# A change to a kernel

A Trainium2 kernel in raw Bass. Each change is traced through the code before it is run; then its result is given, and at the end why.

## The inputs

From the reference program:

~~~python
kernel_name = 'mk_xattn_ffn_d1_seqx_r4_21e250'
~~~

The reference program's inputs, by name, type and shape:

~~~text
x: float32 [16, 256, 256]
ctx_768: float32 [16, 77, 192]
L0_xattn_Wq: float32 [256, 1024]
L0_xattn_Wk: float32 [192, 1024]
L0_xattn_Wv: float32 [192, 1024]
L0_xattn_Wo: float32 [1024, 256]
L0_xattn_bo: float32 [256]
L0_xattn_q_down: float32 [256, 32]
L0_xattn_q_up: float32 [32, 1024]
L0_xattn_q_alpha: float32 [1]
L0_xattn_k_down: float32 [192, 32]
L0_xattn_k_up: float32 [32, 1024]
L0_xattn_k_alpha: float32 [1]
L0_xattn_v_down: float32 [192, 32]
L0_xattn_v_up: float32 [32, 1024]
L0_xattn_v_alpha: float32 [1]
L0_xattn_o_down: float32 [1024, 32]
L0_xattn_o_up: float32 [32, 256]
L0_xattn_o_alpha: float32 [1]
L0_xattn_Wk_ipa: float32 [192, 1024]
L0_xattn_Wv_ipa: float32 [192, 1024]
L0_ffn_gate_w: float32 [256, 8]
L0_ffn_w1: float32 [8, 256, 512]
L0_ffn_w2: float32 [8, 512, 256]
~~~

## The kernel

This version passes the check below. Parts that the changes do not touch are left out, as marked.

~~~python
from contextlib import ExitStack
import concourse.bass as bass
from concourse import mybir
F32 = mybir.dt.float32
F16 = mybir.dt.float16
U32 = mybir.dt.uint32
I32 = mybir.dt.int32
ALU = mybir.AluOpType
ACT = mybir.ActivationFunctionType
AX = mybir.AxisListType.X
P = 128
BATCH, SEQ, DM = 16, 256, 256
HEADS, DH = 16, 64
ID = HEADS * DH
CD, CTX, IPA = 192, 77, 4
ORG = CTX - IPA
RANK = 32
EXPERTS, DFF = 8, 512
PAIRS = HEADS // 2
KD = DM // P
CDR = CD - P
TILES = BATCH * SEQ // P
TPB = SEQ // P
KEYS = HEADS * CTX
WSCALE = 64.0
PSCALE = 64.0
LN_EPS = 1e-5
# ... lines 28 to 39 left out
def build(nc, x, ctx_t, wq, wk, wv, wo, bo, q_down_t, q_up, q_alpha, k_down_t, k_up, k_alpha,
          v_down_t, v_up, v_alpha, o_down_t, o_up, o_alpha, wk_ipa, wv_ipa, gate_w, ffn_w, out):
    stack = ExitStack()
    with stack:
        def sb(name, shape, dt):
            return stack.enter_context(nc.sbuf_tensor(name, shape, dt))
        def sem(name):
            return stack.enter_context(nc.semaphore(name))
        x_sb = sb("x_sb", [P, TILES, DM], F32)
        ffnw = sb("ffnw", [P, 2, 2 * EXPERTS, FW], F16)
        wq_s = sb("wq_s", [P, 2, KD, ID], F16)
        wk_s = sb("wk_s", [P, 2, KD, ID], F16)
# ... lines 52 to 58 left out
        xn = sb("xn", [P, TPB, DM], F32)
        xt_s = sb("xt_s", [P, 2, KD, SEQ], F16)
        prob = sb("prob", [P, TPB, KEYS], F32)
        pt_s = sb("pt_s", [P, 2, HEADS, SEQ], F16)
        ot_s = sb("ot_s", [P, 2, PAIRS, SEQ], F16)
        wstage = sb("wstage", [P, FW], F32)
        bo_sb = sb("bo_sb", [P, DM], F32)
        gate_f = sb("gate_f", [P, KD, EXPERTS], F32)
        ident = sb("ident", [P, P], F32)
# ... lines 68 to 89 left out
        downs = {"q": lora[:, 3328:3584], "k": lora[:, 3584:3776], "v": lora[:, 3776:3968],
                 "o": lora[:, 3968:4992]}
# ... lines 92 to 97 stand in the diff
        ones = sb("ones", [P, P], F16)
        ln2 = sb("ln2", [P, TPB, 2], F32)
        ln2_s = sb("ln2_s", [P, 3, TPB], F32)
        st2 = sb("st2", [P, TPB, 6], F32)
        x2n = xn
        x2t = sb("x2t", [P, KD, SEQ], F32)
# ... lines 104 to 116 left out
        next_row = sb("next_row", [P, EXPERTS], F32)
# ... lines 118 to 129 left out
        ps = stack.enter_context(nc.psum_tensor("ps", [P, 8, 512], F32))
        ps_s, ps_a, ps_b = ps[:, 0:3, :], ps[:, 3:6, :], ps[:, 6:8, :]
# ... lines 132 to 146 left out
        w_split = sem("w_split")
# ... lines 148 to 160 left out
        xt_mm = sem("xt_mm")
        xt_hi = sem("xt_hi")
        xt_split = sem("xt_split")
        q_mm = sem("q_mm")
        q_hi = sem("q_hi")
        q_split = sem("q_split")
        k_mm = sem("k_mm")
        k_hi = sem("k_hi")
        k_split = sem("k_split")
# ... lines 170 to 172 left out
        v_split = sem("v_split")
        vipa_in = sem("vipa_in")
        s_mm = sem("s_mm")
        s_copied = sem("s_copied")
# ... lines 177 to 184 left out
        pt_split = sem("pt_split")
        pv_mm = sem("pv_mm")
        ot_hi = sem("ot_hi")
        ot_split = sem("ot_split")
# ... lines 189 to 197 left out
        ag2_done = sem("ag2_done")
        var2 = sem("var2")
        rstd2 = sem("rstd2")
        x2n_done = sem("x2n_done")
# ... lines 202 to 205 left out
        x2_copied = sem("x2_copied")
# ... lines 207 to 214 left out
        slots = sem("slots")
# ... lines 216 to 232 left out
        consts2 = sem("consts2")
# ... lines 234 to 256 left out
        y_sb = pt_s[:].rearrange("p a h n -> p (a h n)").bitcast(F32)[:, 0:UNROLL * SUB * DM].rearrange(
            "p (s c n) -> p s c n", s=UNROLL, c=SUB)
        xn_flat = xn[:].rearrange("p t d -> p (t d)")
# ... lines 260 to 263 left out
        past_n = x2t[:].rearrange("p k n -> p (k n)")[:, 0:NT * EXPERTS].rearrange("p (t e) -> p t e", t=NT)
        pad_rows = wstage[:].bitcast(I32)[:, 0:SUB * ROW // 2].rearrange("p (c n) -> p c n", c=SUB)
        earlier = wstage[:, 576:576 + NT + NT % 2]
        new_expert = wstage[0:1, 640:640 + NT]
# ... lines 268 to 282 stand in the diff
        def landed(t):
            return 16 * SUB * (t // 2) + 16 * SUB
# ... lines 285 to 319 left out
        def ffn_pool(pool):
            pool.wait_ge(acc_in, 16 * BATCH)
            pool.wait_ge(tab_done, 2)
            def step(t, j):
# ... lines 324 to 333 left out
                pool.tensor_tensor(hold_p[:, 1:2], zero8[:, 0:1], zero8[:, 1:2], ALU.add).then_inc(held, 1)
                for c in range(SUB):
                    pool.indirect_dma_start(
                        out_rows, bass.IndirectOffsetOnAxis(ap=token_of[:, j % UNROLL, c:c + 1], axis=0),
                        y_sb[:, j % UNROLL, c, :], None, bounds_check=TOKENS - 1, oob_is_err=False,
                        compute_op=ALU.add).then_inc(added[p], 16)
# ... lines 340 to 396 left out
        def ffn_act(act):
            def hidden(t, j):
                for half in (0, 1):
# ... lines 400 to 402 left out
                    act.activation(h32[:, half, :], h_ps(j, half), ACT.Silu, scale=1 / WSCALE).then_inc(silu_done, 1)
# ... lines 404 to 406 left out
                    act.activation(hs[:, j % 2, 0, 2 * half:2 * half + 2, :].rearrange("p f n -> p (f n)"),
                                   h32[:, half, :], ACT.Copy).then_inc(h_hi, 1)
# ... lines 409 to 414 left out
        def ffn_dve(dve):
# ... lines 416 to 420 left out
            dve.tensor_copy(pads[:], next_row[0:1, :]).then_inc(tab_done, 1)
# ... lines 422 to 441 left out
            dve.scalar_tensor_tensor(out=adds_before, in0=new_expert, scalar=float(16 * SUB), in1=earlier[0:1, 0:NT],
                                     op0=ALU.mult, op1=ALU.add).then_inc(tab_done, 1)
# ... lines 444 to 448 left out
            def meta_in(t, j):
# ... lines 450 to 453 left out
                dve.scalar_tensor_tensor(out=wt[:, j % UNROLL, :], in0=meta[:, :, 1], scalar=e_of[:, bass.ds(t, 1)],
                                         in1=meta[:, :, 2], op0=ALU.is_equal, op1=ALU.mult).then_inc(wt_done, 1)
# ... lines 456 to 458 left out
            def low(t, j):
                for half in (0, 1):
                    dve.wait_ge(h_hi, 2 * t + half + 1)
                    dve.tensor_tensor(hs[:, j % 2, 1, 2 * half:2 * half + 2, :].rearrange("p f n -> p (f n)"),
                                      h32[:, half, :],
                                      hs[:, j % 2, 0, 2 * half:2 * half + 2, :].rearrange("p f n -> p (f n)"),
                                      ALU.subtract).then_inc(h_split, 1)
# ... lines 466 to 485 left out
        def _(sp):
# ... lines 487 to 492 left out
            def load_job(n):
                j, slot = jobs[n], n % SLOTS
                if n >= SLOTS:
                    sp.wait_ge(w_split, n - SLOTS + 1)
# ... lines 497 to 506 left out
            def load_x(c):
                sp.dma_start(x_sb[:, c * 8:c * 8 + 8, :], x_view[:, c * 8:c * 8 + 8, :]).then_inc(x_in[c], 16)
# ... lines 509 to 517 left out
            for kk, rows in enumerate((P, CDR)):
                sp.dma_start(cstage[kk][0:rows, 0:BATCH * CTX], ctx_t[kk * P:kk * P + rows, :]
                             ).then_inc(ctx_in[kk], 16)
# ... lines 521 to 523 left out
            sp.dma_start(bo_sb[:], bo.rearrange("(a n) -> a n", a=1).to_broadcast([P, DM])).then_inc(misc_in, 16)
            sp.dma_start(gate_f[:], gate_w.rearrange("(k p) e -> p k e", p=P)).then_inc(misc_in, 16)
# ... lines 526 to 531 left out
            sp.dma_start(v_s[ORG:CTX, :, :], vipa_dram[0]).then_inc(vipa_in, 16)
            def store_x1(b):
                sp.wait_ge(x1_done, b + 1)
                sp.dma_start(out_rows[bass.ds(b * SEQ, SEQ), :].rearrange("(t p) d -> p t d", p=P),
                             x_sb[:, bass.ds(b * TPB, TPB), :]).then_inc(acc_in, 16)
# ... lines 537 to 555 left out
        def _(pool):
            pool.memset(ident[:], 0.0).then_inc(consts, 1)
# ... lines 558 to 569 left out
            pool.memset(ident_h[:], 0.0).then_inc(consts2, 1)
            pool.memset(before[:], 0.0).then_inc(consts2, 1)
            pool.memset(ones[:], 1.0).then_inc(consts2, 1)
            pool.iota(next_row[:], [[REGION, EXPERTS]], base=0, channel_multiplier=0,
                      allow_small_or_imprecise_dtypes=True).then_inc(consts2, 1)
            pool.memset(zero8[:], 0.0).then_inc(consts2, 1)
            pool.iota(tok[:], [[P, TILES]], base=0, channel_multiplier=1).then_inc(consts2, 1)
            pool.iota(reg0[:], [[REGION, EXPERTS]], base=0, channel_multiplier=0,
                      allow_small_or_imprecise_dtypes=True).then_inc(consts2, 1)
            pool.iota(steps_of[:], [[RT, TOKENS // RT]], base=0, channel_multiplier=0,
                      allow_small_or_imprecise_dtypes=True).then_inc(consts2, 1)
            pool.iota(tnum[:], [[1, NT]], base=0, channel_multiplier=0,
                      allow_small_or_imprecise_dtypes=True).then_inc(consts2, 1)
            pool.wait_ge(consts2, 9)
            pool.affine_select(out=ident_h[:], in_=ident_h[:], compare_op=ALU.not_equal, fill=1.0, base=0,
                               pattern=[[-1, P]], channel_multiplier=1).then_inc(consts2, 1)
            pool.affine_select(out=before[:], in_=before[:], compare_op=ALU.is_ge, fill=1.0, base=0,
# ... lines 587 to 592 stand in the diff
                pool.wait_ge(w_hi, n + 1)
                for rows, lo, hi in job_parts(jobs[n]):
                    last = pool.tensor_tensor(dst_flat(jobs[n], 1)[0:rows, lo:hi], stage[slot][0:rows, lo:hi],
                                              dst_flat(jobs[n], 0)[0:rows, lo:hi], ALU.subtract)
# ... lines 597 to 599 left out
            def keys(t):
                v = prob[:, t, :].rearrange("p (h j) -> p h j", j=CTX)
                return [(v[:, :, 0:ORG], 0, ORG), (v[:, :, ORG:CTX], 1, IPA)]
            def shift(b, t):
                pool.wait_ge(mx_done, 2 * b + t + 1)
                for v, w, n in keys(t):
                    last = pool.tensor_tensor(v, v, mx[:, t, w, :].unsqueeze(2).to_broadcast([P, HEADS, n]),
                                              ALU.subtract)
                last.then_inc(shifted, 1)
            def normalise(b, t):
                pool.wait_ge(rc_done, 2 * b + t + 1)
                for v, w, n in keys(t):
                    last = pool.tensor_tensor(v, v, rc[:, t, w, :].unsqueeze(2).to_broadcast([P, HEADS, n]),
# ... lines 613 to 621 stand in the diff
            def router_gap(b):
                pool.wait_ge(top_done, b + 1)
                pool.tensor_tensor(gap[:], top[:, :, 1], top[:, :, 0], ALU.subtract).then_inc(gap_done, 1)
            def weigh_picks(b):
# ... lines 626 to 629 left out
                pool.tensor_tensor(w_sum[:], gap_exp[:], minus_one[:], ALU.subtract).then_inc(weigh, 1)
                pool.tensor_copy(meta[:, :, 1], top_i[:, :, 0])
                pool.tensor_copy(row[:, :, META:META + 8].bitcast(I32)[:, :, 0], tok[:, bass.ds(b * TPB, TPB)])
                pool.wait_ge(weigh, 3 * b + 1)
                pool.tensor_tensor(w_a[:], w_sum[:], minus_one[:], ALU.pow).then_inc(weigh, 1)
                pool.wait_ge(weigh, 3 * b + 2)
                pool.tensor_tensor(meta[:, :, 3], w_a[:], gap_exp[:], ALU.mult).then_inc(weigh, 1)
                pool.wait_ge(weigh, 3 * b + 3)
                pool.tensor_tensor(meta[:, :, 2], w_a[:], meta[:, :, 3], ALU.subtract).then_inc(row_meta, 1)
            def scatter(b):
                pool.wait_ge(slots, b + 2)
                pool.wait_ge(row_meta, b + 1)
                pool.wait_ge(row_lo, b + 2)
                pool.tensor_tensor(hold_p[:, 0:1], zero8[:, 0:1], zero8[:, 1:2], ALU.add)
                scatter_pick(0)
            def scatter_pick(pick):
                for t in range(TPB):
                    pool.indirect_dma_start(
# ... lines 648 to 653 stand in the diff
                    rstd_2(b - 1)
                normalise(b, 1)
                if not first:
                    row_low(b - 1)
                pool.wait_ge(xn_done, b + 1)
                xb = x_sb[:, bass.ds(b * TPB, TPB), :]
                pool.tensor_tensor(xb, xb, bo_sb[:].unsqueeze(1).to_broadcast([P, TPB, DM]), ALU.add
                                   ).then_inc(bo_added, 1)
                if not first:
                    router_gap(b - 1)
                pool.wait_ge(fw_hi, b + 1)
                fw = [ffnw[:, part, bass.ds(b, 1), :].rearrange("p e n -> p (e n)") for part in (0, 1)]
                pool.tensor_tensor(fw[1], wstage[:], fw[0], ALU.subtract).then_inc(fw_split, 1)
# ... lines 667 to 678 stand in the diff
            body(BATCH - 1, False, True)
            pool.wait_ge(fw_split, BATCH)
# ... lines 681 to 693 left out
        def ipa_k_hi(act):
            act.wait_ge(ipa_mm, 1)
            act.activation(kipa_s[:, 0].rearrange("p m b i -> p (m b i)"), ps_s[:, 0, :], ACT.Copy,
                           scale=1 / WSCALE).then_inc(ipa_hi, 1)
        def ipa_v_hi(act):
            act.wait_ge(ipa_mm, 2)
            act.activation(vipa_s[:, 0, :], ps_s[0:BATCH * IPA, 1:3, :].rearrange("p c n -> p (c n)"), ACT.Copy,
                           scale=1 / WSCALE).then_inc(ipa_hi, 1)
        @block.scalar
        def _(act):
            def split_job(n):
# ... lines 705 to 709 left out
                scale = WSCALE
                if n in POOL_JOBS:
                    for rows, lo, hi in job_parts(j):
                        last = act.activation(stage[slot][0:rows, lo:hi], stage[slot][0:rows, lo:hi], ACT.Copy,
                                              scale=WSCALE)
                    last.then_inc(w_scaled, 1)
                    act.wait_ge(w_scaled, POOL_JOBS.index(n) + 1)
                    scale = 1.0
                for rows, lo, hi in job_parts(j):
                    last = act.activation(dst_flat(j, 0)[0:rows, lo:hi], stage[slot][0:rows, lo:hi], ACT.Copy,
                                          scale=scale)
                last.then_inc(w_hi, 1)
            def hi_of(dst, src, scale, ready, n, done):
                act.wait_ge(ready, n)
                act.activation(dst, src, ACT.Copy, scale=scale).then_inc(done, 1)
            def normalise_x(b):
                for t in range(TPB):
                    tile = b * TPB + t
                    last = act.activation(
                        xn[:, t, :], x_sb[:, bass.ds(tile, 1), :].rearrange("p t d -> p (t d)"), ACT.Identity,
# ... lines 730 to 743 stand in the diff
                last = act.activation(k_s[:, :, :, ORG:CTX].rearrange("p a m j -> p (a m) j"),
                                      kipa_s[:, :, :, bass.ds(b, 1), :].rearrange("p a m b j -> p (a m) (b j)"),
                                      ACT.Copy)
                last.then_inc(kipa_put, 1)
            def v(b, k):
                hi_of(v_s[0:ORG, 0, k * 512:k * 512 + 512], values_bank(k)[0:ORG, :], 1 / WSCALE, v_mm,
                      2 * b + k + 1, v_hi)
            def copy_scores(b, t):
                act.wait_ge(s_mm, 2 * b + t + 1)
                heads = prob[:, t, :].rearrange("p (c m two j) -> p two c m j", c=2, m=4, two=2)
                for half in (0, 1):
                    last = act.activation(heads[:, half],
                                          ps[:, 2 * half:2 * half + 2, 0:4 * CTX].rearrange("p c (m j) -> p c m j",
                                                                                            m=4), ACT.Copy)
                last.then_inc(s_copied, 1)
            def exp(b, t):
                act.wait_ge(shifted, 2 * b + t + 1)
                act.activation(prob[:, t, :], prob[:, t, :], ACT.Exp, scale=DH ** -0.5).then_inc(exp_done, 1)
            def pt(b, k):
                t, h = k // 4, HPB * (k % 4)
                hi_of(pt_s[0:CTX, 0, h:h + HPB, t * P:t * P + P],
                      probs_bank(k)[0:CTX, :].rearrange("p (h n) -> p h n", h=HPB), PSCALE, t_mm, 8 * b + k + 1,
                      pt_hi)
# ... lines 767 to 779 stand in the diff
            def body(b, first, last, x_left):
                copy_scores(b, 0)
                if not last:
                    xt(b + 1)
                copy_scores(b, 1)
                exp(b, 0)
# ... lines 786 to 826 stand in the diff
                act.wait_ge(ctx_in[kk], 16)
                act.activation(ctx_s[0:rows, 0, kk, :], cstage[kk][0:rows, 0:BATCH * CTX], ACT.Copy).then_inc(c_hi, 1)
# ... lines 829 to 844 left out
            ipa_k_hi(act)
            ipa_v_hi(act)
# ... lines 847 to 859 stand in the diff
            ffn_act(act)
        @block.vector
        def _(dve):
# ... lines 863 to 867 left out
            def layer_stats(n):
# ... lines 869 to 876 left out
                dve.scalar_tensor_tensor(out=tmp[5], in0=tmp[3], scalar=0.25, in1=tmp[4], op0=ALU.mult,
                                         op1=ALU.add).then_inc(ln_var, 1)
                dve.wait_ge(ln_sqrt, n)
                link(dve.reciprocal(ln_rstd[:], ln_std[:]))
                dve.scalar_tensor_tensor(out=ln_mean[:], in0=ln_mean[:], scalar=-1.0, in1=ln_rstd[:], op0=ALU.mult,
                                         op1=ALU.mult).then_inc(ln_ready, 1)
            def lo_of(dst, src, scale, hi, ready, n, done):
                dve.wait_ge(ready, n)
                dve.scalar_tensor_tensor(out=dst, in0=src, scalar=scale, in1=hi, op0=ALU.mult, op1=ALU.subtract
                                         ).then_inc(done, 1)
            def scale_down(n):
                dve.wait_ge(lora_in[n], 48)
                dve.tensor_scalar(downs[lora_jobs[n]], downs[lora_jobs[n]], alphas[:, n:n + 1], 1.0 / RANK, ALU.mult,
                                  ALU.mult).then_inc(downs_ok, 1)
# ... lines 891 to 902 left out
            def job_lo(n):
                j, slot = jobs[n], n % SLOTS
                dve.wait_ge(w_hi, n + 1)
                for rows, lo, hi in job_parts(j):
                    last = dve.scalar_tensor_tensor(
                        out=dst_flat(j, 1)[0:rows, lo:hi], in0=stage[slot][0:rows, lo:hi], scalar=WSCALE,
                        in1=dst_flat(j, 0)[0:rows, lo:hi], op0=ALU.mult, op1=ALU.subtract)
                last.then_inc(w_split, 1)
            dve.memset(hold[:], 0.0).then_inc(slots, 1)
            dve.memset(gap[:], 0.0).then_inc(row_lo, 1)
            for w in (wk_s, wv_s, kipaw, vipaw, ctx_s):
# ... lines 914 to 916 left out
            def bn(first, count):
                for t in range(first, first + count):
                    if t % 8 == 0:
# ... lines 920 to 926 stand in the diff
                      q_s[:, 0, 2 * k:2 * k + 2, :].rearrange("p m n -> p (m n)"), q_hi, 4 * b + k + 1, q_split)
            def k_(b, k):
# ... lines 929 to 935 stand in the diff
                lo_of(v_s[0:ORG, 1, k * 512:k * 512 + 512], values_bank(k)[0:ORG, :], 1 / WSCALE,
                      v_s[0:ORG, 0, k * 512:k * 512 + 512], v_hi, 2 * b + k + 1, v_split)
            def keys(t):
                vw = prob[:, t, :].rearrange("p (h j) -> p h j", j=CTX)
                return [(vw[:, :, 0:ORG], 0), (vw[:, :, ORG:CTX], 1)]
            def maxima(b, t):
                dve.wait_ge(s_copied, 2 * b + t + 1)
# ... lines 943 to 945 left out
            def sums(b, t):
                dve.wait_ge(exp_done, 2 * b + t + 1)
                for vw, w in keys(t):
                    last = dve.tensor_reduce(sm[:, t, w, :], vw, AX, ALU.add)
                last.then_inc(sum_done, 1)
                dve.wait_ge(sum_done, 2 * b + t + 1)
                dve.reciprocal(rc[:, t], sm[:, t]).then_inc(rc_done, 1)
            def pt(b, k):
                t, h = k // 4, HPB * (k % 4)
                lo_of(pt_s[0:CTX, 1, h:h + HPB, t * P:t * P + P],
                      probs_bank(k)[0:CTX, :].rearrange("p (h n) -> p h n", h=HPB), PSCALE,
                      pt_s[0:CTX, 0, h:h + HPB, t * P:t * P + P], pt_hi, 8 * b + k + 1, pt_split)
            def ot(b, k):
                lo_of(ot_s[:, 1, 2 * k:2 * k + 2, :].rearrange("p m n -> p (m n)"), heads_bank(k),
                      1 / (PSCALE), ot_s[:, 0, 2 * k:2 * k + 2, :].rearrange("p m n -> p (m n)"), ot_hi,
                      4 * b + k + 1, ot_split)
            def residual(b):
# ... lines 963 to 969 stand in the diff
                for t in range(TPB):
                    tile = b * TPB + t
                    last = dve.bn_stats(st2[:, t, :], x_sb[:, bass.ds(tile, 1), :].rearrange("p t d -> p (t d)"))
                last.then_inc(st2_done, 1)
                dve.wait_ge(st2_done, b + 1)
                dve.memset(hold[:], 0.0)
# ... lines 976 to 990 stand in the diff
                def step(self, ins):
                    self.n += 1
                    ins.then_inc(route, 1)
                    dve.wait_ge(route, self.b * self.per + self.n)
            ROUTE = 3
            def pick_experts(b):
# ... lines 997 to 1003 stand in the diff
                dve.wait_ge(top_done, b + 1)
                dve.memset(hold[:], 0.0)
                for t in range(TPB):
                    last = dve.max_index(top_i[:, t, :], top[:, t, :], logits[t])
# ... lines 1008 to 1011 left out
                    top_i[:, :, 0:TOPK].rearrange("p t k -> p k t").unsqueeze(3).to_broadcast(shape), ALU.is_equal
                ).then_inc(picks_done, 1)
# ... lines 1014 to 1023 stand in the diff
                    dve.tensor_reduce(slot_i[:].rearrange("p k t -> p (k t)"),
                                      picked[:].rearrange("p k t e -> p (k t) e"), AX, ALU.add).then_inc(slots, 1)
                assert c.n == ROUTE, c.n
            def body(b, first, last):
# ... lines 1028 to 1031 left out
                sums(b, 0)
                if not last:
                    q(b + 1, 0)
                if not first:
# ... lines 1036 to 1066 stand in the diff
            scale_down(2)
            job_lo(0)
# ... lines 1069 to 1071 left out
            for kk, rows in enumerate((P, CDR)):
                lo_of(ctx_s[0:rows, 1, kk, :], cstage[kk][0:rows, 0:BATCH * CTX], 1.0, ctx_s[0:rows, 0, kk, :],
                      c_hi, kk + 1, c_split)
# ... lines 1075 to 1085 left out
            dve.scalar_tensor_tensor(
                out=kipa_s[:, 1].rearrange("p m b i -> p (m b i)"), in0=ps_s[:, 0, :], scalar=1 / WSCALE,
                in1=kipa_s[:, 0].rearrange("p m b i -> p (m b i)"), op0=ALU.mult, op1=ALU.subtract
            ).then_inc(ipa_split, 2)
            dve.wait_ge(ipa_hi, 2)
            dve.scalar_tensor_tensor(
# ... lines 1092 to 1105 stand in the diff
        @block.tensor
        def _(pe):
            def product(o, lhs, rhs, terms):
                steps = [(n, a, c) for n in range(terms) for a, c in THREE]
                for i, (n, a, c) in enumerate(steps):
                    last = pe.matmul(o, lhs(a, n), rhs(c, n), start=(i == 0), stop=(i == len(steps) - 1))
                return last
            def lora_products(j):
                li = lora_jobs.index(j)
                for u in range(4):
                    if 4 * li + u >= 3:
                        pe.wait_ge(lora_add, 4 * li + u - 2)
                    bank = (4 * li + u) % 3
                    if j == "o":
                        for c in (0, 1):
                            p = 2 * u + c
                            last = pe.matmul(ps_s[:, bank, c * DM:c * DM + DM], downs[j][:, p * P:p * P + P], ups[j],
                                             start=True, stop=True)
                    else:
                        kk, n = u // 2, u % 2
                        rows = P if kk == 0 or j == "q" else CDR
                        last = pe.matmul(ps_s[0:rows, bank, :], downs[j][:, kk * P:kk * P + rows],
                                         ups[j][:, n * 512:n * 512 + 512], start=True, stop=True)
                    last.then_inc(lora_mm, 1)
            def transpose_x(b):
                pe.wait_ge(xn_done, b + 1)
# ... lines 1132 to 1138 stand in the diff
                    o = (m % 2) * SEQ
                    last = product(queries_bank(k)[:, o:o + SEQ], lambda a, n: wq_s[:, a, n, m * P:m * P + P],
                                   lambda a, n: xt_s[:, a, n, :], KD)
                last.then_inc(q_mm, 1)
            def context(part, kk, b):
                return ctx_s[:, part, kk, bass.ds(b * ORG, ORG)]
# ... lines 1145 to 1151 stand in the diff
                product(values_bank(k)[0:ORG, :], lambda a, n: context(a, n, b),
                        lambda a, n: wv_s[:, a, n, k * 512:k * 512 + 512], KD).then_inc(v_mm, 1)
            def scores(b, t):
                pe.wait_ge(s_copied, 2 * b + t)
                if t == 0:
                    pe.wait_ge(q_split, 4 * b + 4)
                    pe.wait_ge(k_split, 2 * b + 2)
# ... lines 1159 to 1166 left out
            def transpose_probs(b, k):
                t, h = k // 4, HPB * (k % 4)
                if k % 4 == 0:
                    pe.wait_ge(p_ready, 2 * b + t + 1)
                for c in range(HPB):
                    last = pe.transpose(probs_bank(k)[0:CTX, c * P:c * P + P],
                                        prob[:, t, (h + c) * CTX:(h + c + 1) * CTX], ident[:])
                last.then_inc(t_mm, 1)
            def attend(b, k):
# ... lines 1176 to 1181 left out
                                             v_s[:, a, h * DH:h * DH + DH], pt_s[:, c, h, :],
                                             start=(i == 0), stop=(i == 2))
# ... lines 1184 to 1190 stand in the diff
            pe.wait_ge(consts, 3)
            pe.wait_ge(consts2, 11)
# ... lines 1193 to 1196 left out
            pe.wait_ge(w_split, 1)
            pe.wait_ge(xt_split, 1)
            for k in range(4):
                if k == 3:
                    pe.wait_ge(q_split, 1)
                queries(0, k)
            pe.wait_ge(rows_zeroed, 1)
# ... lines 1204 to 1209 stand in the diff
            for m in range(PAIRS):
                last = product(ps_s[:, 0, m * 64:m * 64 + 64], lambda a, n: kipaw[:, a, n, m * P:m * P + P],
                               lambda a, n: ctx_s[:, a, n, BATCH * ORG:BATCH * CTX], KD)
            last.then_inc(ipa_mm, 1)
            pe.wait_ge(w_split_p, 2)
            for c in (0, 1):
# ... lines 1216 to 1245 stand in the diff
                for pick in range(TOPK):
                    pe.matmul(bank[:, 8:16], ones[:], picks[:, pick, 0, :], start=False, stop=(pick == TOPK - 1))
                for t in range(TPB):
                    for pick in range(TOPK):
                        last = pe.matmul(bank[:, 16:24], ones[:], picks[:, pick, t, :], start=(t + pick == 0),
                                         stop=(t + pick == TPB + TOPK - 2))
# ... lines 1252 to 1320 stand in the diff
            body(BATCH - 1, False, True)
            for t in range(TPB):
# ... lines 1323 to 1325 left out
            rank(BATCH - 1)
            ffn_pe(pe, product)
# ... lines 1328 to 1354 left out
~~~

## The check

Each version is built for the chip and then run in the instruction-level simulator with its race detector on. The run must end, and the outputs must be finite and agree with the reference within bounds. A version can fail by a data race, a semaphore race, a deadlock, NaN or inf, wrong values, a read of memory that it has not written, or a refusal by the build. The simulator fills memory that was never written with NaN and refuses most reads of bytes that still belong to an earlier tile.

## Change 1, to the kernel above

~~~diff
--- before.py
+++ after.py
@@ -92,6 +92,7 @@
         hold = sb("hold", [P, 1], F32)
         hold_p = sb("hold_p", [P, 2], F32)
         minus_half = sb("minus_half", [P, TPB], F32)
+        eps = sb("eps", [P, TPB], F32)
         minus_one = sb("minus_one", [P, TPB], F32)
         ident_h = sb("ident_h", [P, P], F16)
         before = sb("before", [P, P], F16)
@@ -268,15 +269,18 @@
         adds_before = wstage[0:1, 704:704 + NT].bitcast(I32)
         tx_ps = [ps_s[:, s, :].bitcast(F16) for s in (0, 1)]
         def probs_bank(k):
-            return (ps_s[:, 0, :], ps_s[:, 1, :], ps_a[:, 2, :], ps_a[:, 0, :], ps_a[:, 1, :])[k % 5]
+            return ps[:, (0, 1, 2, 3, 7, 0, 1, 2)[k], :]
         def queries_bank(k):
-            return ps_a[:, (k + 1) % 3, :]
+            return ps[:, (6, 7, 4, 6)[k], :]
+        def keys_bank(k):
+            return ps[:, 5 + k, :]
         def values_bank(k):
-            return (ps_a[:, 2, :], ps_b[:, 1, :])[k]
+            return ps[:, (7, 4)[k], :]
         def scores_bank(half, m):
             return ps[:, 2 * half + m // 4, m % 4 * CTX:(m % 4 + 1) * CTX]
         def heads_bank(k):
-            return (ps_b[:, 1, :], ps_b[:, 0, :], ps_s[:, 0, :], ps_s[:, 1, :])[k]
+            return ps[:, 4 + k, :]
+        x_bank, x2_bank, out_bank, router_bank, rank_bank = (ps[:, n, :] for n in (4, 4, 5, 3, 3))
         def h_ps(t, j):
             n = 2 * (t % 2) + j
             return ps_a[:, n, :] if n < 3 else ps_s[:, 2, :]
@@ -587,6 +591,7 @@
                                pattern=[[-1, P]], channel_multiplier=1).then_inc(consts2, 1)
             pool.memset(minus_half[:], -0.5).then_inc(consts2, 1)
             pool.memset(minus_one[:], -1.0).then_inc(consts2, 1)
+            pool.memset(eps[:], LN_EPS).then_inc(consts2, 1)
             pool.memset(v_s[:], 0.0).then_inc(zeroed, 1)
             for n in POOL_JOBS:
                 slot = n % SLOTS
@@ -613,9 +618,14 @@
                                               ALU.mult)
                 last.then_inc(p_ready, 1)
             def rstd_2(b):
-                pool.wait_ge(consts2, 13)
-                pool.wait_ge(var2, b + 1)
-                pool.tensor_tensor(ln2_s[:, 2, :], ln2_s[:, 0, :], minus_half[:], ALU.pow).then_inc(rstd2, 1)
+                pool.wait_ge(consts2, 14)
+                pool.wait_ge(ag2_done, b + 1)
+                pool.tensor_tensor(ln2_s[:, 0, :], ln2[:, :, 1], eps[:], ALU.add).then_inc(var2, 1)
+                pool.tensor_tensor(ln2_s[:, 1, :], ln2[:, :, 0], minus_one[:], ALU.mult)
+                pool.wait_ge(var2, 2 * b + 1)
+                pool.tensor_tensor(ln2_s[:, 2, :], ln2_s[:, 0, :], minus_half[:], ALU.pow).then_inc(var2, 1)
+                pool.wait_ge(var2, 2 * b + 2)
+                pool.tensor_tensor(ln2_s[:, 1, :], ln2_s[:, 1, :], ln2_s[:, 2, :], ALU.mult).then_inc(rstd2, 1)
             def row_low(b):
                 pool.wait_ge(row_hi, b + 1)
                 pool.tensor_tensor(row[:, :, DM:2 * DM], x2n[:], row[:, :, 0:DM], ALU.subtract).then_inc(row_lo, 1)
@@ -648,6 +658,7 @@
                         rows_dram, bass.IndirectOffsetOnAxis(ap=slot_i[:, pick, t:t + 1], axis=0),
                         row_words[:, t, :], None).then_inc(scattered, 16)
             def body(b, first, last):
+                shift(b, 0)
                 shift(b, 1)
                 normalise(b, 0)
                 if not first:
@@ -667,12 +678,8 @@
                 if not first:
                     weigh_picks(b - 1)
                     scatter(b - 1)
-                if not last:
-                    shift(b + 1, 0)
-                if not first:
                     scatter_pick(1)
             pool.wait_ge(misc_in, 32)
-            shift(0, 0)
             body(0, True, False)
             with pool.Fori(1, BATCH - 1) as b:
                 body(b, False, False)
@@ -730,14 +737,14 @@
                         bias=ln_mean[:, bass.ds(tile, 1)], scale=ln_rstd[:, bass.ds(tile, 1)])
                 last.then_inc(xn_done, 1)
             def xt(b):
-                hi_of(xt_s[:, 0].rearrange("p k n -> p (k n)"), ps_a[:, 2, :], 1.0, xt_mm, b + 1, xt_hi)
+                hi_of(xt_s[:, 0].rearrange("p k n -> p (k n)"), x_bank, 1.0, xt_mm, b + 1, xt_hi)
             def q(b, k):
                 hi_of(q_s[:, 0, 2 * k:2 * k + 2, :].rearrange("p m n -> p (m n)"), queries_bank(k),
                       1 / WSCALE, q_mm, 4 * b + k + 1, q_hi)
             def k_(b, k):
                 act.wait_ge(k_mm, 2 * b + k + 1)
                 last = act.activation(k_s[:, 0, 4 * k:4 * k + 4, 0:ORG],
-                                      ps_b[:, 1 - k, 0:4 * ORG].rearrange("p (m j) -> p m j", m=4), ACT.Copy,
+                                      keys_bank(k)[:, 0:4 * ORG].rearrange("p (m j) -> p m j", m=4), ACT.Copy,
                                       scale=1 / WSCALE)
                 last.then_inc(k_hi, 1)
             def put_kipa(b):
@@ -767,13 +774,20 @@
             def ot(b, k):
                 hi_of(ot_s[:, 0, 2 * k:2 * k + 2, :].rearrange("p m n -> p (m n)"), heads_bank(k),
                       1 / (PSCALE), pv_mm, 4 * b + k + 1, ot_hi)
+            def normalise_2(b):
+                act.wait_ge(rstd2, b + 1)
+                for t in range(TPB):
+                    last = act.activation(
+                        x2n[:, t, :], x_sb[:, bass.ds(b * TPB + t, 1), :].rearrange("p t d -> p (t d)"), ACT.Identity,
+                        bias=ln2_s[:, 1, t:t + 1], scale=ln2_s[:, 2, t:t + 1])
+                last.then_inc(x2n_done, 1)
             def row_high(b):
                 act.wait_ge(x2n_done, b + 1)
                 act.wait_ge(scattered, 64 * b + 16)
                 act.activation(row[:, :, 0:DM], x2n[:], ACT.Copy).then_inc(row_hi, 1)
             def x2t_copy(b):
                 act.wait_ge(x2_mm, b + 1)
-                act.activation(x2t[:].rearrange("p k n -> p (k n)"), ps_s[:, 2, :], ACT.Copy).then_inc(x2_copied, 1)
+                act.activation(x2t[:].rearrange("p k n -> p (k n)"), x2_bank, ACT.Copy).then_inc(x2_copied, 1)
             def gap_e(b):
                 act.wait_ge(gap_done, b + 1)
                 act.activation(gap_exp[:], gap[:], ACT.Exp).then_inc(gap_expd, 1)
@@ -786,41 +800,47 @@
                 if not last:
                     q(b + 1, 0)
                     q(b + 1, 1)
+                exp(b, 1)
+                if not last:
                     q(b + 1, 2)
-                exp(b, 1)
+                    q(b + 1, 3)
+                v(b, 0)
                 if first:
                     act.wait_ge(pt_zeroed, 1)
                 pt(b, 0)
-                if not last:
-                    q(b + 1, 3)
                 pt(b, 1)
+                v(b, 1)
+                if not first:
+                    normalise_2(b - 1)
                 pt(b, 2)
                 pt(b, 3)
-                if not first:
-                    x2t_copy(b - 1)
                 if not last:
                     k_(b + 1, 0)
+                pt(b, 4)
+                pt(b, 5)
+                if not last:
                     k_(b + 1, 1)
                     put_kipa(b + 1)
-                for k in range(4, 8):
-                    pt(b, k)
-                    if k == 4 and not first:
-                        row_high(b - 1)
+                if not first:
+                    x2t_copy(b - 1)
+                pt(b, 6)
+                pt(b, 7)
+                if not first:
+                    row_high(b - 1)
                 act.wait_ge(fw_in, 16 * b + 16)
                 act.activation(wstage[:], wstage[:], ACT.Copy, scale=WSCALE).then_inc(fw_scaled, 1)
                 act.wait_ge(fw_scaled, b + 1)
                 act.activation(ffnw[:, 0, bass.ds(b, 1), :].rearrange("p e n -> p (e n)"), wstage[:], ACT.Copy
                                ).then_inc(fw_hi, 1)
+                ot(b, 0)
+                ot(b, 1)
+                if not first:
+                    gap_e(b - 1)
                 if x_left:
                     act.wait_ge(row_lo, b + 1)
                     normalise_x(b + 2)
-                for k in range(4):
-                    ot(b, k)
-                if not first:
-                    gap_e(b - 1)
-                if not last:
-                    v(b + 1, 0)
-                    v(b + 1, 1)
+                ot(b, 2)
+                ot(b, 3)
             split_job(0)
             split_job(1)
             for kk, rows in enumerate((P, CDR)):
@@ -847,13 +867,12 @@
             act.wait_ge(ipa_split, 4)
             put_kipa(0)
             normalise_x(1)
-            v(0, 0)
-            v(0, 1)
             body(0, True, False, True)
             with act.Fori(1, BATCH - 2) as b:
                 body(b, False, False, True)
             body(BATCH - 2, False, False, False)
             body(BATCH - 1, False, True, False)
+            normalise_2(BATCH - 1)
             row_high(BATCH - 1)
             x2t_copy(BATCH - 1)
             gap_e(BATCH - 1)
@@ -920,7 +939,7 @@
                         dve.wait_ge(x_in[t // 8], 16)
                     dve.bn_stats(stats[:, t, :], x_sb[:, t, :]).then_inc(st_done, 1)
             def xt(b):
-                lo_of(xt_s[:, 1].rearrange("p k n -> p (k n)"), ps_a[:, 2, :], 1.0,
+                lo_of(xt_s[:, 1].rearrange("p k n -> p (k n)"), x_bank, 1.0,
                       xt_s[:, 0].rearrange("p k n -> p (k n)"), xt_hi, b + 1, xt_split)
             def q(b, k):
                 lo_of(q_s[:, 1, 2 * k:2 * k + 2, :].rearrange("p m n -> p (m n)"), queries_bank(k), 1 / WSCALE,
@@ -929,7 +948,7 @@
                 dve.wait_ge(k_hi, 2 * b + k + 1)
                 last = dve.scalar_tensor_tensor(
                     out=k_s[:, 1, 4 * k:4 * k + 4, 0:ORG],
-                    in0=ps_b[:, 1 - k, 0:4 * ORG].rearrange("p (m j) -> p m j", m=4), scalar=1 / WSCALE,
+                    in0=keys_bank(k)[:, 0:4 * ORG].rearrange("p (m j) -> p m j", m=4), scalar=1 / WSCALE,
                     in1=k_s[:, 0, 4 * k:4 * k + 4, 0:ORG], op0=ALU.mult, op1=ALU.subtract)
                 last.then_inc(k_split, 1)
             def v(b, k):
@@ -963,7 +982,7 @@
                 dve.wait_ge(wo_mm, b + 1)
                 dve.wait_ge(bo_added, b + 1)
                 xb = x_sb[:, bass.ds(b * TPB, TPB), :].rearrange("p t d -> p (t d)")
-                dve.scalar_tensor_tensor(out=xb, in0=ps_b[:, 0, :], scalar=1 / WSCALE, in1=xb, op0=ALU.mult,
+                dve.scalar_tensor_tensor(out=xb, in0=out_bank, scalar=1 / WSCALE, in1=xb, op0=ALU.mult,
                                          op1=ALU.add).then_inc(x1_done, 1)
                 dve.wait_ge(x1_done, b + 1)
                 dve.memset(hold[:], 0.0)
@@ -976,15 +995,6 @@
                 for t in range(TPB):
                     last = dve.bn_aggr(ln2[:, t, :], st2[:, t, :])
                 last.then_inc(ag2_done, 1)
-                dve.wait_ge(ag2_done, b + 1)
-                dve.tensor_scalar(ln2_s[:, 0, :], ln2[:, :, 1], LN_EPS, None, ALU.add).then_inc(var2, 1)
-            def normalise_2(b):
-                dve.wait_ge(rstd2, b + 1)
-                for t in range(TPB):
-                    last = dve.tensor_scalar(
-                        x2n[:, t, :], x_sb[:, bass.ds(b * TPB + t, 1), :].rearrange("p t d -> p (t d)"),
-                        ln2[:, t, 0:1], ln2_s[:, 2, t:t + 1], ALU.subtract, ALU.mult)
-                last.then_inc(x2n_done, 1)
             class Chain:
                 def __init__(self, b, per):
                     self.b, self.per, self.n = b, per, 0
@@ -997,7 +1007,7 @@
                 c = Chain(b, ROUTE)
                 dve.wait_ge(lg_mm, b + 1)
                 dve.memset(hold[:], 0.0)
-                logits = [ps_s[:, 2, t * EXPERTS:(t + 1) * EXPERTS] for t in range(TPB)]
+                logits = [router_bank[:, t * EXPERTS:(t + 1) * EXPERTS] for t in range(TPB)]
                 for t in range(TPB):
                     last = dve.max(top[:, t, :], logits[t])
                 last.then_inc(top_done, 1)
@@ -1014,10 +1024,10 @@
                 return c
             def place_rows(b, c):
                 dve.wait_ge(rank_mm, b + 1)
-                rank = ps_a[:, 1, 0:TPB * EXPERTS].rearrange("p (t e) -> p t e", t=TPB)
+                rank = rank_bank[:, 0:TPB * EXPERTS].rearrange("p (t e) -> p t e", t=TPB)
                 c.step(dve.tensor_tensor(place[:], rank, next_row[:].unsqueeze(1).to_broadcast([P, TPB, EXPERTS]),
                                          ALU.add))
-                dve.tensor_tensor(next_row[:], ps_a[:, 1, TPB * EXPERTS:(TPB + 1) * EXPERTS], next_row[:], ALU.add)
+                dve.tensor_tensor(next_row[:], rank_bank[:, TPB * EXPERTS:(TPB + 1) * EXPERTS], next_row[:], ALU.add)
                 c.step(dve.tensor_tensor(
                     picked[:], picks[:], place[:].unsqueeze(1).to_broadcast([P, TOPK, TPB, EXPERTS]), ALU.mult))
                 with nc.allow_low_precision(reason="whole numbers below 2 ** 24"):
@@ -1036,31 +1046,32 @@
                     residual(b - 1)
                 if not last:
                     q(b + 1, 1)
+                sums(b, 1)
+                if not last:
                     q(b + 1, 2)
-                sums(b, 1)
+                    q(b + 1, 3)
+                v(b, 0)
                 pt(b, 0)
-                if not last:
-                    q(b + 1, 3)
                 pt(b, 1)
-                if not first:
-                    normalise_2(b - 1)
+                v(b, 1)
                 pt(b, 2)
                 pt(b, 3)
                 if not last:
                     k_(b + 1, 0)
-                for k in range(4, 8):
-                    pt(b, k)
+                pt(b, 4)
+                pt(b, 5)
                 if not last:
                     k_(b + 1, 1)
+                pt(b, 6)
+                pt(b, 7)
                 if not first:
                     chain = pick_experts(b - 1)
-                for k in range(4):
-                    ot(b, k)
-                if not last:
-                    v(b + 1, 0)
-                    v(b + 1, 1)
+                ot(b, 0)
+                ot(b, 1)
                 if not first:
                     place_rows(b - 1, chain)
+                ot(b, 2)
+                ot(b, 3)
             scale_down(0)
             scale_down(1)
             job_adds(0)
@@ -1092,14 +1103,11 @@
                 out=vipa_s[:, 1, :], in0=ps_s[0:BATCH * IPA, 1:3, :].rearrange("p c n -> p (c n)"),
                 scalar=1 / WSCALE, in1=vipa_s[:, 0, :], op0=ALU.mult, op1=ALU.subtract
             ).then_inc(ipa_split, 2)
-            v(0, 0)
-            v(0, 1)
             body(0, True, False)
             with dve.Fori(1, BATCH - 1) as b:
                 body(b, False, False)
             body(BATCH - 1, False, True)
             residual(BATCH - 1)
-            normalise_2(BATCH - 1)
             place_rows(BATCH - 1, pick_experts(BATCH - 1))
             ffn_dve(dve)
         THREE = ((0, 0), (0, 1), (1, 0))
@@ -1132,7 +1140,7 @@
                 for kk in range(KD):
                     for t in range(TPB):
                         c = kk * SEQ + t * P
-                        last = pe.transpose(ps_a[:, 2, c:c + P], xn[:, t, kk * P:kk * P + P], ident[:])
+                        last = pe.transpose(x_bank[:, c:c + P], xn[:, t, kk * P:kk * P + P], ident[:])
                 last.then_inc(xt_mm, 1)
             def queries(b, k):
                 for m in (2 * k, 2 * k + 1):
@@ -1145,7 +1153,7 @@
             def new_keys(b, k):
                 for m in range(4 * k, 4 * k + 4):
                     o = (m % 4) * ORG
-                    last = product(ps_b[:, 1 - k, o:o + ORG], lambda a, n: wk_s[:, a, n, m * P:m * P + P],
+                    last = product(keys_bank(k)[:, o:o + ORG], lambda a, n: wk_s[:, a, n, m * P:m * P + P],
                                    lambda a, n: context(a, n, b), KD)
                 last.then_inc(k_mm, 1)
             def new_values(b, k):
@@ -1184,7 +1192,7 @@
                 last.then_inc(pv_mm, 1)
             def project(b, t):
                 pe.wait_ge(ot_split, 4 * b + 4)
-                last = product(ps_b[:, 0, t * DM:t * DM + DM], lambda a, n: ot_s[:, a, n, t * P:t * P + P],
+                last = product(out_bank[:, t * DM:t * DM + DM], lambda a, n: ot_s[:, a, n, t * P:t * P + P],
                                lambda a, n: wo_s[:, a, n, :], PAIRS)
                 if t == TPB - 1:
                     last.then_inc(wo_mm, 1)
@@ -1204,6 +1212,7 @@
             pe.wait_ge(c_split, 2)
             pe.wait_ge(w_split, 2)
             new_keys(0, 0)
+            pe.wait_ge(q_split, 4)
             new_keys(0, 1)
             pe.wait_ge(w_split_p, 1)
             pe.wait_ge(lora_add, 16)
@@ -1216,30 +1225,25 @@
                 last = product(ps_s[0:BATCH * IPA, 1 + c, :], lambda a, n: ctx_s[:, a, n, BATCH * ORG:BATCH * CTX],
                                lambda a, n: vipaw[:, a, n, c * 512:c * 512 + 512], KD)
             last.then_inc(ipa_mm, 1)
-            pe.wait_ge(w_split, 3)
-            pe.wait_ge(q_split, 4)
-            new_values(0, 0)
-            pe.wait_ge(k_split, 1)
-            new_values(0, 1)
             pe.wait_ge(ipa_split, 4)
             def transpose_2(b):
                 pe.wait_ge(x2n_done, b + 1)
                 for kk in range(KD):
                     for t in range(TPB):
                         c = kk * SEQ + t * P
-                        last = pe.transpose(ps_s[:, 2, c:c + P], x2n[:, t, kk * P:kk * P + P], ident[:])
+                        last = pe.transpose(x2_bank[:, c:c + P], x2n[:, t, kk * P:kk * P + P], ident[:])
                 last.then_inc(x2_mm, 1)
             def router(b):
                 pe.wait_ge(x2_copied, b + 1)
                 for t in range(TPB):
                     c = t * EXPERTS
                     for kk in range(KD):
-                        last = pe.matmul(ps_s[:, 2, c:c + EXPERTS], x2t[:, kk, t * P:t * P + P], gate_f[:, kk, :],
+                        last = pe.matmul(router_bank[:, c:c + EXPERTS], x2t[:, kk, t * P:t * P + P], gate_f[:, kk, :],
                                          start=(kk == 0), stop=(kk == KD - 1))
                 last.then_inc(lg_mm, 1)
             def rank(b):
                 pe.wait_ge(picks_done, b + 1)
-                bank = ps_a[:, 1, :]
+                bank = rank_bank
                 for pick in range(TOPK):
                     pe.matmul(bank[:, 0:16], before[:], picks[:, pick].rearrange("p t e -> p (t e)"),
                               start=(pick == 0), stop=False)
@@ -1252,69 +1256,64 @@
                 last.then_inc(rank_mm, 1)
             def body(b, first, last):
                 if not first:
-                    pe.wait_ge(ot_split, 4 * b)
+                    pe.wait_ge(slots, b)
                 scores(b, 0)
                 if not last:
-                    pe.wait_ge(v_split, 2 * b + 1)
+                    if not first:
+                        pe.wait_ge(ot_split, 4 * b - 3)
                     transpose_x(b + 1)
                 if not first:
-                    pe.wait_ge(v_split, 2 * b + 2)
                     project(b - 1, 0)
                 scores(b, 1)
                 if not first:
                     project(b - 1, 1)
                 if not last:
                     pe.wait_ge(xt_split, b + 2)
-                    if not first:
-                        pe.wait_ge(slots, b)
-                    pe.wait_ge(pt_split, 8 * b)
                     queries(b + 1, 0)
                     queries(b + 1, 1)
-                    pe.wait_ge(s_copied, 2 * b + 2)
                     queries(b + 1, 2)
-                else:
-                    pe.wait_ge(slots, b)
-                    pe.wait_ge(pt_split, 8 * b)
+                    pe.wait_ge(q_split, 4 * b + 5)
+                    queries(b + 1, 3)
+                    pe.wait_ge(q_split, 4 * b + 6)
+                if first:
+                    pe.wait_ge(w_split, 3)
+                new_values(b, 0)
                 pe.wait_ge(s_copied, 2 * b + 2)
                 transpose_probs(b, 0)
                 transpose_probs(b, 1)
                 if not last:
-                    pe.wait_ge(q_split, 4 * b + 5)
-                    queries(b + 1, 3)
-                    pe.wait_ge(q_split, 4 * b + 6)
+                    pe.wait_ge(q_split, 4 * b + 7)
+                new_values(b, 1)
                 transpose_probs(b, 2)
-                if not last:
-                    pe.wait_ge(q_split, 4 * b + 7)
                 transpose_probs(b, 3)
+                if not last:
+                    new_keys(b + 1, 0)
+                pe.wait_ge(v_split, 2 * b + 1)
+                transpose_probs(b, 4)
+                pe.wait_ge(pt_split, 8 * b + 1)
+                transpose_probs(b, 5)
+                if not last:
+                    pe.wait_ge(q_split, 4 * b + 8)
+                    new_keys(b + 1, 1)
+                pe.wait_ge(v_split, 2 * b + 2)
                 if not first:
                     transpose_2(b - 1)
-                if not last:
-                    if first:
-                        pe.wait_ge(v_split, 2)
-                    new_keys(b + 1, 0)
-                    new_keys(b + 1, 1)
-                    pe.wait_ge(q_split, 4 * b + 8)
-                for k in range(4, 8):
-                    if k >= 5:
-                        pe.wait_ge(pt_split, 8 * b + k - 4)
+                for k in (6, 7):
+                    pe.wait_ge(pt_split, 8 * b + k - 4)
                     transpose_probs(b, k)
+                pe.wait_ge(pt_split, 8 * b + 4)
                 if not first:
                     router(b - 1)
-                pe.wait_ge(pt_split, 8 * b + 8)
-                pe.wait_ge(v_split, 2 * b + 2)
                 pe.wait_ge(vipa_in, 16 * b + 16)
                 if first:
                     pe.wait_ge(w_split_p, 3)
                 for k in range(4):
-                    if k < 2 and not last:
-                        pe.wait_ge(k_split, 2 * b + 3 + k)
+                    pe.wait_ge(pt_split, 8 * b + 5 + k)
+                    if k in (1, 2) and not last:
+                        pe.wait_ge(k_split, 2 * b + 2 + k)
                     attend(b, k)
-                if not last:
-                    new_values(b + 1, 0)
-                    pe.wait_ge(ot_split, 4 * b + 1)
-                    new_values(b + 1, 1)
-                if not first:
-                    rank(b - 1)
+                    if k == 1 and not first:
+                        rank(b - 1)
             body(0, True, False)
             with pe.Fori(1, BATCH - 1) as b:
                 body(b, False, False)
~~~

### Trace

1. Hunks in order.
 - `eps` is a new [P, TPB] F32 tile.
 - PSUM map: probs (0,1,2,3,7,0,1,2), queries (6,7,4,6), keys 5/6, values 7/4, heads 4..7, x and x2 bank 4, out bank 5, router and rank bank 3. Scores stay on banks 0-3.
 - Pool: one more memset; `rstd_2` now makes var+eps, -mean, pow and the product; `shift(b, 0)` moves to the body's head.
 - ACT: `normalise_2` arrives from DVE; `v(b, ·)` moves into body b; the order changes.
 - DVE: bank names, the same reorder, and `normalise_2` and the eps add are removed.
 - PE: bank names, new waits, `new_values(b, ·)` inside body b, `rank` after `attend(b, 1)`.

2. `eps` and its count. Increments of `consts2`: nine before the first wait, two affine_selects, minus_half, minus_one, eps = 14. `pool.wait_ge(consts2, 14)` therefore covers eps. PE's 11 still names the first eleven, issued by one engine.

3. `rstd_2`. For b=0 the incs are var2 1 (add) and 2 (pow), with waits on 1 and 2; for b=7, waits 15 and 16. The -mean product has no inc; is it complete when the last product reads `ln2_s[:, 1, :]`? It sits before the pow in the queue, which the Trainium skill calls strict FIFO for GpSimd, and pow's completion is waited for. Each partition's data stays on its own Q7 core, so the skill's warning about another core's partitions does not apply. All operands are SBUF fp32, legal on Pool.

4. Overwrites of those statistics. DVE rewrites `ln2` in the next `residual(b)`, behind `dve.wait_ge(bo_added, b + 1)`; Pool issues that add after `rstd_2(b-1)`. Pool rewrites `ln2_s` in `rstd_2(b)` during body b+1; in body b its `row_low(b-1)` waited for `row_hi`, which ACT raises after `normalise_2(b-1)`. Both are ordered.

5. ACT `normalise_2` writes x2n, which is xn. Readers to clear: `transpose_x(b+1)` is done, because ACT `xt(b+1)` earlier in the body waits xt_mm. `row_low(b-2)`: rstd2 at b comes from Pool after `row_low(b-2)` in program order, also at b=15 where body 14 has no normalise_x. `transpose_2(b-2)` was awaited by `x2t_copy`. Then `normalise_x(b+2)` overwrites behind `row_lo` b+1 and the earlier x2_mm wait. `row_high` waits x2n_done despite being on the same engine. The bias `-mean*rstd` and scale `rstd` give the same value as before.

6. Bank 4. In body b: transpose_x waits ot_split 4b-3, which is ot(b-1,0), the last user. At b=0 the last user is query 2, closed by the new `pe.wait_ge(q_split, 4)`. queries 2 follows xt_split b+2. new_values 1 follows q_split 4b+7, the value of q(b+1,2). transpose_2 follows v_split 2b+2. attend 0 follows router, which waits x2_copied; at b=0 the v_split wait suffices. For the last body, values 1 follows project's ot_split 4b.

7. Bank 5. project(b-1) waits ot_split 4b. `residual(b-1)` reads it; does anything hold new_keys(b+1, 0) back? No direct wait, but DVE runs residual before q(b+1, 1), and PE waited for q_split 4b+6, which is that q. attend 1 waits k_split 2b+3, the low half of keys 0. In body 15, pt_split comes from DVE after residual(14).

8. Bank 6. queries 0 follows ot_split 4b; at b=0, scores waits k_split 2. queries 3 follows q_split 4b+5. new_keys 1 follows q_split 4b+8. attend 2 waits k_split 2b+4. The setup case has query 0, then query 3 after q_split 1, then keys 1 after q_split 4. The DVE and ACT setup order of q and k_ is partly left out; PE needs only the queries issued before that wait.

9. Bank 7. queries 1 after ot(b-1,3); values 0 after q_split 4b+6; probs 4 after v_split 2b+1; attend 3 after pt_split 8b+8, which includes index 4. Clean.

10. Banks 0-3. Probs 0-3 need s_copied 2b+2. Probs 5, 6, 7 reuse banks 0, 1, 2 with pt_split 8b+1, 8b+2, 8b+3. Router on bank 3 waits 8b+4, which is index 3. rank waits picks_done, after max and max_index read the logits. scores(b+1) must follow place_rows(b-1): slots is 1 from the memset plus b places = b+1, and body b+1 waits b+1. At b=1 the value 1 is met by the memset, and no rank exists yet. After body 15, router(15) is left out in part; project's ot_split 64 lies behind place_rows(14) on DVE.

11. attend's inputs. attend k takes heads 4k..4k+3 of both tiles: pt indices k and 4+k, so 8b+5+k is exact. Both value halves were waited for through v_split 2b+2. v(b) overwrites v_s only after v_mm, behind attend(b-1) on PE. w_split 3 moved into body 0 before the first new_values. The v_s memset precedes the Pool jobs raising w_split_p, which PE awaits before.

12. Deadlock, body b. PE: q0 q1 q2, q3, v0, t0 t1, v1, t2 t3, k0, t4 t5, k1, x2, t6 t7, router, attend 0 1, rank, attend 2 3. ACT: q0 q1, exp, q2 q3, v0, pt0 pt1, v1, normalise_2, pt2 pt3, k0, pt4 pt5, k1, x2t, pt6 pt7, row_high, ot0 ot1, gap, normalise_x, ot2 ot3. DVE agrees, with place_rows between ot1 and ot2. normalise_2(b-1) needs Pool after normalise(b, 0), which needs sums(b, 0) and residual(b-1), both early on DVE. gap_e needs Pool router_gap, after row_low, which needs ACT's earlier row_high. Pool's head shift(b, 0) follows scatter(b-2), which needs slots b from DVE's previous body. No cycle appears.

13. Remaining overwrites. DVE rewrites slot_i after ot1, behind row_high's `scattered` wait. `top` is rewritten after router, hence after ACT's earlier gap_e. Operand shapes fit: keys take 292 of 512 columns, and five names unpack five banks.

14. Weighing: no fault found. The riskiest access is new_keys(b+1, 0) into bank 5 against residual's read, closed by `pe.wait_ge(q_split, 4 * b + 6)` through DVE order. The leftover doubt is the unseen setup and tail. The forecast is a pass.

Verdict before the run: it passes the check (chance of passing: 83 in 100).

### Result

The version passed the check. It also gave the right result on a Trainium2 chip.

## Why change 1 passed

A near version failed with a data race:

~~~text
PsumBankConflict: PSUM bank conflict (core 0): PE WRITE(ps) and the earlier Activation READ(ps) both use PSUM bank 6, partitions 0-31, and nothing orders them: the earlier instruction is Activation instruction #23 and engine PE is only synchronized with Activation instructions through #20.
Prior Instruction I-1113 : ACT Activation wait:S[q_mm]>=4 out=[dt.float16@q_s_set+1536:[[4096, 128], [1, 512]]] in=[dt.float32@ps_set+3072:[[4096, 128], [1, 512]], 0, 0.015625, 0] func=ActivationFunctionType.Copy  update:S[q_hi]++1
[cut]
~~~

From that version to this one:

~~~diff
--- before.py
+++ after.py
@@ -1213,4 +1213,5 @@
             pe.wait_ge(w_split, 2)
             new_keys(0, 0)
+            pe.wait_ge(q_split, 4)
             new_keys(0, 1)
             pe.wait_ge(w_split_p, 1)
~~~

The easiest place to break is setup. The new map puts query 3 and key half 1 in one bank: `return ps[:, (6, 7, 4, 6)[k], :]` gives bank 6 for k=3, and `return ps[:, 5 + k, :]` gives bank 6 for k=1. In the earlier kernel these were banks 4 and 6, so `new_keys(0, 1)` needed no wait for query 3's readers.

The near version lacks only `pe.wait_ge(q_split, 4)`. Its message names the pair's engines and bank: a PE write against Activation #23, waiting `S[q_mm]>=4`, input offset 3072 = 6 × 512, output offset 1536 = 3 × 512. That is ACT's high-half read of query 3. PE was ordered with Activation only through #20. The PE write is very likely `new_keys(0, 1)`, the line right after the missing wait.

With the wait, DVE raises `q_split` to 4 only after its own read of bank 6, and that `lo_of` waited for `q_hi` 4. Both readers are thus finished. In the loop, `pe.wait_ge(q_split, 4 * b + 8)` does the same job.

The deciding rule comes from the message, and the PSUM skill page agrees: two engines must not use the same bank and quadrant unordered. This version passed the simulator and gave the right result on a chip; the near version on a chip is not run.

The trace in hindsight. The deciding step is 8, which follows bank 6 through setup: "query 0, then query 3 after q_split 1, then keys 1 after q_split 4". That is the pair in the near version's message. Step 14 ranks bank 5 as riskiest, while the near failure lay in bank 6, already closed in step 8.

Recounted: 14 increments of `consts2`, `q_split` 4b+6 for q(b+1, 1), `slots` b+1, and 4 × 73 = 292 key columns.

Step 8 leaves the setup order of ACT and DVE partly unseen, step 10 the tail after body 15, and step 11 the line that raises `w_split_p`. The pass settles these for this version in the simulator, and the chip run gave the right result.

To carry over. When PSUM banks are renumbered, check the setup code before the loop as well as the loop: for each bank that gains a new pair of users, find the wait by which the next PE write follows both the ACT and the DVE read.
